# A change to a kernel

A Trainium2 kernel in Tile for eight cores. Each change is traced through the code before it is run; then its result is given, and at the end why.

## The inputs

From the reference program:

~~~python
kernel_name = 'mk_decoder_postln_d1_seqx_r8_f8f59e'
~~~

The reference program's inputs, by name, type and shape, before any split over the cores:

~~~text
x: bfloat16 [16, 100, 128]
ctx_1024: bfloat16 [16, 1444, 128]
fside_Bx16_0: bfloat16 [16, 16]
L0_attn_g_norm: bfloat16 [128]
L0_attn_w_qkv: bfloat16 [128, 384]
L0_attn_b_qkv: bfloat16 [384]
L0_attn_w_proj: bfloat16 [128, 128]
L0_attn_b_proj: bfloat16 [128]
L0_xattn_ln1_w: bfloat16 [128]
L0_xattn_ln1_b: bfloat16 [128]
L0_xattn_ln2_w: bfloat16 [128]
L0_xattn_ln2_b: bfloat16 [128]
L0_xattn_Wq: bfloat16 [128, 1024]
L0_xattn_Wkv: bfloat16 [128, 2048]
L0_xattn_Wout: bfloat16 [1024, 128]
L0_ffn_w_q: bfloat16 [128, 2048]
L0_ffn_bn_gamma: bfloat16 [2048]
L0_ffn_bn_beta: bfloat16 [2048]
L0_ffn_keys: bfloat16 [8, 32, 2, 128]
L0_ffn_down_embed: bfloat16 [1024, 128]
L0_ffn_up_embed: bfloat16 [1024, 128]
~~~

## The kernel

This version passes the check below.

~~~python
import ml_dtypes
import numpy as np
import concourse.bass as bass
from concourse import mybir
F = mybir.ActivationFunctionType
A = mybir.AluOpType
X = mybir.AxisListType.X
f32 = mybir.dt.float32
bf = mybir.dt.bfloat16
SH = ("core_a", "core_b", "hbm")
B, S, D, H, DH, C = 2, 100, 128, 16, 64, 1444
NC = 12
CR = [128] * 11 + [36]
BIG = 2.0 ** 60
LN3 = 1.0986122886681098
NT = B * S
NU = 13
NP = NU * 16
def input_shard_spec():
    return {
        "x": (SH, None, None),
        "ctx_1024": (SH, None, None),
        "fside_Bx16_0": (SH, None),
    }
def _consts():
    half = D // 2
    inv = (1.0 / np.power(np.float32(10000.0), np.arange(half, dtype=np.float32) / np.float32(half))).astype(np.float32)
    ang = (np.arange(S, dtype=np.float32)[:, None] * inv[None]).astype(np.float64)
    c = np.round(np.cos(ang)).T
    s = np.round(np.sin(ang)).T
    cosT = np.concatenate([c, c], 0)
    sinT = np.concatenate([-s, s], 0)
    ident = np.eye(D)
    c0 = np.eye(D)
    c0[0, :] = -1.0
    c0[0, 0] = 0.0
    pack = np.concatenate([ident, c0, cosT, cosT, sinT, sinT], 1).astype(ml_dtypes.bfloat16)
    k = np.arange(128)[:, None] % 64
    r2 = (k == np.arange(64)[None]).astype(np.float32)
    i = np.arange(1024)[None] // 32
    j = np.arange(1024)[None] % 32
    sel = (k == i).astype(np.float32) + (k == 32 + j).astype(np.float32)
    m = (np.arange(128)[:, None] % 16 == np.arange(16)[None]).astype(np.float32)
    pack2 = np.concatenate([r2, sel, m], 1).astype(ml_dtypes.bfloat16)
    return pack, pack2
def kernel(tc, ins, outs):
    nc = tc.nc
    V, G, AC, PE, SP = nc.vector, nc.gpsimd, nc.scalar, nc.tensor, nc.sync
    ins = {k: v[(slice(None),) * len(v.shape)] for k, v in ins.items()}
    out = outs[0][:, :, :]
    p1, p2 = _consts()
    cst = nc.inline_tensor(p1, name="cpack")
    cst2 = nc.inline_tensor(p2, name="cpack2")
    from contextlib import ExitStack
    with ExitStack() as es:
        cp = es.enter_context(tc.sbuf_pool(name="const", bufs=1))
        wk = es.enter_context(tc.sbuf_pool(name="work", bufs=2))
        ep = es.enter_context(tc.sbuf_pool(name="epool", bufs=4))
        psc = es.enter_context(tc.psum_pool(name="psc", bufs=2))
        pm = es.enter_context(tc.psum_pool(name="pm", bufs=2))
        es2 = ExitStack()
        pu = es2.enter_context(tc.psum_pool(name="pu", bufs=1))
        kept = {}
        def T(shape, dt, name):
            if name not in kept:
                kept[name] = cp.tile(shape, dt, name=name)
            return kept[name]
        def mm(o, l, r, start=True, stop=True, **k):
            return PE.matmul(o, lhsT=l, rhs=r, start=start, stop=stop, **k)
        AC.preload_act_table_set("natural_log_exp_and_others")
        xs = T([S, B, D], bf, "xs")
        SP.dma_start(out=xs[:], in_=ins["x"].rearrange("b s d -> s b d"))
        cpk = T([D, 656], bf, "cpk")
        SP.dma_start(out=cpk[:], in_=cst[:, :])
        ident, c0, rope = cpk[:, 0:128], cpk[:, 128:256], cpk[:, 256:656]
        wqkv = T([D, 384], bf, "wqkv")
        SP.dma_start(out=wqkv[:], in_=ins["L0_attn_w_qkv"])
        vr = T([37, D], bf, "vr")
        for i, n in enumerate(["L0_attn_g_norm", "L0_xattn_ln1_w", "L0_xattn_ln1_b", "L0_xattn_ln2_w", "L0_xattn_ln2_b"]):
            (AC if i < 3 else SP).dma_start(out=vr[i : i + 1, :], in_=ins[n].unsqueeze(0))
        ctxs = []
        def load_ctx(b):
            ct = T([128, NC, D], bf, f"ctx{b}")
            for lo, hi in ((0, 6), (6, 11)):
                SP.dma_start(out=ct[:, lo:hi, :], in_=ins["ctx_1024"][b, lo * 128 : hi * 128, :].rearrange("(c p) d -> p c d", p=128))
            SP.dma_start(out=ct[0:36, 11, :], in_=ins["ctx_1024"][b, 1408:1444, :])
            ctxs.append(ct)
        bqkv = T([128, 384], bf, "bqkv")
        V.memset(bqkv[:], 0.0)
        G.dma_start(out=bqkv[0:1, :], in_=ins["L0_attn_b_qkv"].unsqueeze(0))
        G.dma_start(out=vr[5:21, :], in_=ins["L0_ffn_bn_gamma"].rearrange("(r d) -> r d", d=D))
        G.dma_start(out=vr[21:37, :], in_=ins["L0_ffn_bn_beta"].rearrange("(r d) -> r d", d=D))
        load_ctx(0)
        wproj = T([D, D], bf, "wproj")
        SP.dma_start(out=wproj[:], in_=ins["L0_attn_w_proj"])
        bproj = T([S, D], bf, "bproj")
        G.dma_start(out=bproj[:], in_=ins["L0_attn_b_proj"].unsqueeze(0).broadcast_to([S, D]))
        fb = T([128, B * H], bf, "fb")
        G.dma_start(out=fb[:], in_=ins["fside_Bx16_0"].rearrange("b h -> (b h)").unsqueeze(0).broadcast_to([128, B * H]))
        wkv = T([D, 2048], bf, "wkv")
        SP.dma_start(out=wkv[:, 0:1024], in_=ins["L0_xattn_Wkv"][:, 0:1024])
        wq = T([D, 1024], bf, "wq")
        SP.dma_start(out=wq[:], in_=ins["L0_xattn_Wq"])
        SP.dma_start(out=wkv[:, 1024:2048], in_=ins["L0_xattn_Wkv"][:, 1024:2048])
        wout = T([D, 8, D], bf, "wout")
        SP.dma_start(out=wout[:], in_=ins["L0_xattn_Wout"].rearrange("(c p) d -> p c d", p=128))
        load_ctx(1)
        wfq = T([D, 2048], bf, "wfq")
        SP.dma_start(out=wfq[:], in_=ins["L0_ffn_w_q"])
        keys = T([D, 4, D], bf, "keys")
        SP.dma_start(out=keys[:], in_=ins["L0_ffn_keys"].rearrange("h k p d -> (h k p) d").rearrange("(c r) d -> r c d", r=128))
        cpk2 = T([D, 1104], bf, "cpk2")
        SP.dma_start(out=cpk2[:], in_=cst2[:, :])
        R2, SEL, SM = cpk2[:, 0:64], cpk2[:, 64:1088], cpk2[:, 1088:1104]
        down = T([D, 8, D], bf, "down")
        SP.dma_start(out=down[:], in_=ins["L0_ffn_down_embed"].rearrange("(c p) d -> p c d", p=128))
        up = T([D, 8, D], bf, "up")
        SP.dma_start(out=up[:], in_=ins["L0_ffn_up_embed"].rearrange("(c p) d -> p c d", p=128))
        SMx = T([128, 16, 32], bf, "SMx")
        epsA = T([128, 1], f32, "epsA")
        V.memset(epsA[:], 1e-6)
        epsL = T([128, 1], f32, "epsL")
        V.memset(epsL[:], 1e-5)
        epsQ = T([128, 1], f32, "epsQ")
        V.memset(epsQ[:], 1e-10)
        ones = T([128, S], bf, "ones")
        V.memset(ones[:], 1.0)
        def rstd(dst, src, eps, scale=1.0):
            t = wk.tile(list(src.shape), f32, name="lnv", tag="lnv")
            n = src.shape[0]
            AC.activation(t[:], src, F.Ln, bias=eps[0:n, :], scale=scale)
            AC.activation(dst, t[:], F.Exp, scale=-0.5)
        def stats(src, n):
            st = wk.tile([n, 6], f32, name="st6", tag="st6")
            mv = wk.tile([n, 2], f32, name="mv2", tag="mv2")
            V.bn_stats(st[:], src)
            V.bn_aggr(mv[:], st[:])
            return mv
        vp = psc.tile([128, 37], bf, name="vp", tag="sc")
        PE.transpose(vp[:], vr[:], ident[0:37, 0:37])
        vc = T([128, 37], f32, "vc")
        V.tensor_copy(vc[:], vp[:])
        gn, l1w, l1b, l2w, l2b = (vc[:, i : i + 1] for i in range(5))
        gam, bet = vc[:, 5:21], vc[:, 21:37]
        base = T([S, B, D], f32, "base")
        x1 = T([S, B, D], f32, "x1")
        lnT = T([128, B, S], bf, "lnT")
        asc = LN3 / float(np.sqrt(np.float32(D)))
        wsw = T([D, 2, D], bf, "wsw")
        bsw = T([128, 2, D], bf, "bsw")
        wv4, bv4 = wqkv[:, 0:256].rearrange("p (i k) -> p i k", i=2), bqkv[:, 0:256].rearrange("p (i k) -> p i k", i=2)
        for t in range(2):
            G.tensor_copy(bsw[:, :, t * 64 : t * 64 + 64], bv4[:, :, 64 - t * 64 : 128 - t * 64])
            G.tensor_copy(wsw[:, :, t * 64 : t * 64 + 64], wv4[:, :, 64 - t * 64 : 128 - t * 64])
        def self_attn(b):
            slots = [(pu, "u0"), (pu, "u1")] if b == 0 else [(pm, "m"), (pm, "m")]
            turn = [0]
            def pt(shape, dt, name):
                pool, tag = slots[turn[0] % 2]
                turn[0] += 1
                return pool.tile(shape, dt, name=name, tag=tag)
            ssq = wk.tile([S, 1], f32, name="ssq", tag="ssq")
            junk = wk.tile([S, D], f32, name="junk", tag="junk")
            xb = xs[:, b, :]
            V.scalar_tensor_tensor(junk[:], xb, 1.0, xb, A.mult, A.mult, accum_out=ssq[:])
            yield
            rs = wk.tile([S, 1], f32, name="rs", tag="rs")
            rstd(rs[:], ssq[:], epsA, 1.0 / D)
            yield
            dhi = wk.tile([S, S], bf, name="dhi", tag="dhi")
            dlo = wk.tile([S, S], bf, name="dlo", tag="dlo")
            V.tensor_scalar(dhi[:], ident[0:S, 0:S], rs[:], None, A.mult)
            V.scalar_tensor_tensor(dlo[:], ident[0:S, 0:S], rs[:], dhi[:], A.mult, A.subtract)
            yield
            hps = pt([128, S], f32, "hps")
            mm(hps[:], xb, dhi[:], True, False)
            mm(hps[:], xb, dlo[:], False, True)
            yield
            hh = wk.tile([128, S], bf, name="hh", tag="hh")
            hl = wk.tile([128, S], bf, name="hl", tag="hl")
            V.tensor_scalar(hh[:], hps[:], gn, None, A.mult)
            V.scalar_tensor_tensor(hl[:], hps[:], gn, hh[:], A.mult, A.subtract)
            yield
            qk = pt([128, 4, S], f32, "qk")
            for i in range(4):
                o = qk[:, i, :]
                w, wb = (wqkv[:, i * 128 : i * 128 + 128], bqkv[:, i * 128 : i * 128 + 128]) if i < 2 else (wsw[:, i - 2], bsw[:, i - 2])
                mm(o, wb, ones[:], i == 0, False, skip_group_check=True)
                mm(o, w, hh[:], False, False, skip_group_check=True)
                mm(o, w, hl[:], False, i == 3, skip_group_check=True)
            vps = pt([S, D], f32, "vps")
            mm(vps[:], ones[:], bqkv[:, 256:384], True, False)
            mm(vps[:], hh[:], wqkv[:, 256:384], False, False)
            mm(vps[:], hl[:], wqkv[:, 256:384], False, True)
            yield
            t1 = wk.tile([128, 4, S], f32, name="t1", tag="t1")
            qr = wk.tile([128, 2, S], f32, name="qr", tag="qr")
            V.tensor_tensor(t1[:], qk[:], rope.rearrange("p (i s) -> p i s", s=S), A.mult)
            V.tensor_tensor(qr[:], t1[:, 0:2], t1[:, 2:4], A.add)
            yield
            vsb = wk.tile([S, D], bf, name="vsb", tag="vsb")
            AC.copy(vsb[:], vps[:])
            sps = pt([S, S], f32, "sps")
            mm(sps[:], qr[:, 0, :], qr[:, 1, :])
            yield
            mx = wk.tile([S, 1], f32, name="mx", tag="mx")
            V.tensor_reduce(mx[:], sps[:], axis=X, op=A.max)
            nmx = wk.tile([S, 1], f32, name="nmx", tag="nmx")
            V.tensor_scalar(nmx[:], mx[:], -asc, None, A.mult)
            yield
            ee = wk.tile([S, S], bf, name="ee", tag="ee")
            esum = wk.tile([S, 1], f32, name="esum", tag="esum")
            AC.activation(ee[:], sps[:], F.Exp, bias=nmx[:], scale=asc, accum_out=esum[:])
            yield
            etp = pt([S, S], bf, "etp")
            PE.transpose(etp[:], ee[:], ident[0:S, 0:S])
            yield
            et = wk.tile([S, S], bf, name="et", tag="et")
            V.tensor_copy(et[:], etp[:])
            ers = wk.tile([S, 1], f32, name="ers", tag="ers")
            V.reciprocal(ers[:], esum[:])
            yield
            ops = pt([128, S], f32, "ops")
            mm(ops[:], vsb[:], et[:])
            yield
            oT = wk.tile([128, S], bf, name="oT", tag="oT")
            V.tensor_copy(oT[:], ops[:])
            yield
            yps = pt([S, D], f32, "yps")
            mm(yps[:], oT[:], wproj[:])
            yield
            G.tensor_tensor(base[:, b, :], xb, xb, A.add)
            G.tensor_tensor(base[:, b, :], base[:, b, :], bproj[:], A.add)
            pre = wk.tile([S, D], f32, name="pre", tag="pre")
            V.scalar_tensor_tensor(pre[:], yps[:], ers[:], base[:, b, :], A.mult, A.add)
            yield
            mv = stats(pre[:], S)
            yield
            r2 = wk.tile([S, 1], f32, name="r2", tag="r2")
            rstd(r2[:], mv[:, 1:2], epsQ, 1.0 + 1e-5)
            yield
            xh = wk.tile([S, D], bf, name="xh", tag="xh")
            V.tensor_scalar(xh[:], pre[:], mv[:, 0:1], r2[:], A.subtract, A.mult)
            yield
            ltp = pt([128, S], bf, "ltp")
            PE.transpose(ltp[:], xh[:], ident[0:S, 0:S])
            yield
            V.tensor_scalar(lnT[:, b, :], ltp[:], l2w, l2b, A.mult, A.add)
            yield
            late.append((b, pre, mv))
        late = []
        def make_x1():
            b, pre, mv = late.pop(0)
            r1 = wk.tile([S, 1], f32, name="r1", tag="r1")
            rstd(r1[:], mv[:, 1:2], epsL)
            G.tensor_scalar(x1[:, b, :], pre[:], mv[:, 0:1], r1[:], A.subtract, A.mult)
        zs, zTs = [], []
        def ctx_norm(b):
            st = wk.tile([128, NC, 6], f32, name="cst6", tag="cst6")
            V.memset(st[:], 1.0)
            for c in range(NC):
                r = CR[c]
                V.bn_stats(st[0:r, c, :], ctxs[b][0:r, c, :])
                yield
            mu = wk.tile([128, NC], f32, name="cmu", tag="cmu")
            dm = wk.tile([128, NC], f32, name="cdm", tag="cdm")
            m2 = wk.tile([128, NC], f32, name="cm2", tag="cm2")
            V.tensor_tensor(mu[:], st[:, :, 1], st[:, :, 4], A.add)
            V.tensor_tensor(dm[:], st[:, :, 1], st[:, :, 4], A.subtract)
            V.tensor_tensor(m2[:], st[:, :, 2], st[:, :, 5], A.add)
            yield
            V.scalar_tensor_tensor(dm[:], dm[:], 32.0, dm[:], A.mult, A.mult)
            V.tensor_scalar(mu[:], mu[:], 0.5, None, A.mult)
            V.tensor_tensor(m2[:], m2[:], dm[:], A.add)
            rc = wk.tile([128, NC], f32, name="rc", tag="rc")
            yield
            rstd(rc[:], m2[:], epsL, 1.0 / D)
            yield
            nm = wk.tile([128, NC], f32, name="cnm", tag="cnm")
            V.scalar_tensor_tensor(nm[:], mu[:], -1.0, rc[:], A.mult, A.mult)
            z = T([128, NC, D], bf, f"z{b}")
            zT = T([128, NC, D], bf, f"zT{b}")
            G.memset(z[:, 11, :], 0.0)
            G.memset(zT[:, 11, :], 0.0)
            def apply(eng, cc):
                r = CR[cc]
                eng.tensor_scalar(z[0:r, cc, :], ctxs[b][0:r, cc, :], mu[0:r, cc : cc + 1], rc[0:r, cc : cc + 1], A.subtract, A.mult)
            if b == 1:
                for cc in range(NC):
                    apply(V if cc % 2 else G, cc)
                    if cc % 2:
                        yield
            for g in range(3):
                p = psc.tile([128, 4, D], bf, name="zp", tag="sc") if b == 0 else pm.tile([128, 4, D], bf, name="zpm", tag="m")
                for c in range(4):
                    cc = g * 4 + c
                    r = CR[cc]
                    if b == 0 and cc >= 8:
                        apply(G, cc)
                    elif b == 0 and cc in (1, 3, 6):
                        AC.activation(z[0:r, cc, :], ctxs[b][0:r, cc, :], F.Identity, bias=nm[0:r, cc : cc + 1], scale=rc[0:r, cc : cc + 1])
                    elif b == 0:
                        apply(V, cc)
                    PE.transpose(p[:, c, 0:r], z[0:r, cc, :], ident[0:r, 0:r])
                    yield
                if g < 2:
                    AC.copy(zT[:, g * 4 : g * 4 + 4, :], p[:])
                else:
                    AC.copy(zT[:, 8:11, :], p[:, 0:3, :])
                    AC.copy(zT[:, 11, 0:36], p[:, 3, 0:36])
            G.memset(z[:, 0:11, 0:1], 1.0)
            G.memset(z[0:36, 11, 0:1], 1.0)
            zs.append(z)
            zTs.append(zT)
        dw = T([128, D], bf, "dw")
        AT = T([128, D], bf, "AT")
        wkT = T([128, 8, D], bf, "wkT")
        wv2 = T([128, 1024], bf, "wv2")
        f1 = T([128, B, 8], f32, "f1")
        f0 = T([128, B, 8], f32, "f0")
        kpad = T([128, 8, 2, 4, 32], bf, "kpad")
        kp2 = T([128, 8, 2, 4, 32], bf, "kp2")
        ktc = T([128, 2, 8, 32], bf, "ktc")
        ktg = T([128, 2, 8, 32], f32, "ktg")
        beh = T([128, 16, 2], bf, "beh")
        b0 = T([128, 8], f32, "b0")
        dnT = T([128, 1024], bf, "dnT")
        def prep_small():
            G.tensor_scalar(dw[:], ident, l1w, None, A.mult)
            fbv = fb[:].rearrange("p (b c t) -> p b c t", b=B, t=2)
            for t in range(2):
                sl = slice(t * 64, t * 64 + 64)
                G.tensor_copy(f0[sl], fbv[sl, :, :, t])
                G.tensor_scalar(f1[sl], fbv[sl, :, :, t], 1.0, None, A.add)
            G.tensor_scalar(AT[:], c0, l1w, None, A.mult)
            G.tensor_copy(AT[:, 0:1], l1b)
        def prep_wk():
            p = psc.tile([128, 8, D], f32, name="wkp", tag="sc")
            for c in range(8):
                mm(p[:, c, :], wkv[:, c * 128 : c * 128 + 128], dw[:])
            for g in range(2):
                AC.copy(wkT[:, g * 4 : g * 4 + 4, :], p[:, g * 4 : g * 4 + 4, :])
                yield
        def prep_wv():
            for g in range(2):
                p = pm.tile([128, 512], f32, name="wvp", tag="m")
                mm(p[:], AT[:], wkv[:, 1024 + g * 512 : 1536 + g * 512])
                V.tensor_copy(wv2[:, g * 512 : g * 512 + 512], p[:])
        def prep_dn():
            p = psc.tile([128, 1024], bf, name="dp", tag="sc")
            for c in range(8):
                PE.transpose(p[:, c * 128 : c * 128 + 128], down[:, c, :], ident)
            AC.copy(dnT[:], p[:])
        def prep_keys():
            G.memset(kpad[:], 0.0)
            G.memset(kp2[:], 0.0)
            p = pm.tile([128, 512], bf, name="kp", tag="m")
            for c in range(4):
                PE.transpose(p[:, c * 128 : c * 128 + 128], keys[:, c, :], ident)
            pv = p[:].rearrange("p (h k t) -> p h k t", k=32, t=2)
            for t in range(2):
                V.tensor_copy(ktc[:, t], pv[:, :, :, t])
                for r in range(2):
                    G.tensor_copy(kpad[:, :, t, 2 * r + t, :], ktc[:, t])
                G.tensor_tensor(ktg[:, t], ktc[:, t], gam[:, t * 8 : t * 8 + 8].unsqueeze(2).broadcast_to([128, 8, 32]), A.mult)
            G.tensor_copy(beh[:, :, 0], bet)
            G.tensor_tensor(beh[:, :, 1], bet, beh[:, :, 0], A.subtract)
            p = pm.tile([128, 8, 2], f32, name="b0p", tag="m")
            for h in range(8):
                for t in range(2):
                    mm(p[:, h], kpad[:, h, t].rearrange("p a k -> p (a k)"), beh[:, t * 8 + h], h == 0 and t == 0, h == 7 and t == 1, skip_group_check=True)
            V.tensor_reduce(b0[:], p[:], axis=X, op=A.add)
        x2 = T([S, B, D], f32, "x2")
        x2T = T([128, NT], bf, "x2T")
        qTf = T([128, 16, NP], bf, "qTf")
        G.memset(qTf[:, :, NT:NP], 0.0)
        bst = T([128, B, 16, 6], f32, "bst")
        gT = T([128, 8, NP], bf, "gT")
        G.memset(gT[:, :, NT:NP], 0.0)
        qzs = [T([128, 4, 2, S], bf, f"qz{i}") for i in range(4)]
        for i in range(4):
            (V if i == 0 else G).memset(qzs[i][:], 0.0)
        def make_q(b, g):
            qz = qzs[b * 2 + g]
            first = b == 0 and g == 0
            for k in range(2):
                p = pm.tile([128, 2, S], f32, name="qp", tag="m")
                for c in range(2):
                    cc = g * 4 + k * 2 + c
                    mm(p[:, c, :], wq[:, cc * 128 : cc * 128 + 128], lnT[:, b, :])
                for c in range(2):
                    for t in range(2):
                        cc = g * 4 + k * 2 + c
                        sl = slice(t * 64, t * 64 + 64)
                        if first and k == 1:
                            AC.activation(qz[sl, k * 2 + c, t, :], p[sl, c, :], F.Identity, bias=f0[sl, b, cc : cc + 1], scale=f1[sl, b, cc : cc + 1])
                        else:
                            V.tensor_scalar(qz[sl, k * 2 + c, t, :], p[sl, c, :], f1[sl, b, cc : cc + 1], f0[sl, b, cc : cc + 1], A.mult, A.add)
            qq = wk.tile([128, 2, 4 * S], bf, name="qq", tag="qq", bufs=4)
            for k in range(2):
                p2 = pm.tile([128, 2, 2 * S], f32, name="qp2", tag="m")
                for c in range(2):
                    mm(p2[:, c, :], wkT[:, g * 4 + k * 2 + c, :], qz[:, k * 2 + c].rearrange("p t s -> p (t s)"))
                if first and k == 1:
                    AC.copy(qq[:, k, :], p2[:].rearrange("p c s -> p (c s)"))
                else:
                    V.tensor_copy(qq[:, k, :], p2[:].rearrange("p c s -> p (c s)"))
            return qq
        def segment(b, g, qq, hooks):
            U = [pu.tile([128, 400], f32, name=f"U{t}", tag=f"u{t}") for t in range(2)]
            Es = []
            def av(c):
                for t in range(2):
                    mm(U[t][:], zs[b][:, c, :], Es[c][:, t, :], c == 0, c == NC - 1)
            for c in range(NC):
                sc = psc.tile([128, 2, 512], f32, name="sc", tag="sc")
                for t in range(2):
                    mm(sc[:, t, 0:400], zTs[b][:, c, :], qq[:, t, :])
                E = ep.tile([128, 2, 400], bf, name="E", tag="E")
                AC.activation(E[:], sc[:, :, 0:400], F.Exp, scale=DH ** -0.5)
                Es.append(E)
                if c > 1:
                    av(c - 2)
                if c in hooks:
                    hooks[c]()
            av(NC - 2)
            av(NC - 1)
            Us = [wk.tile([128, 400], bf, name=f"Us{t}", tag=f"Us{t}") for t in range(2)]
            V.tensor_copy(Us[0][:], U[0][:])
            AC.copy(Us[1][:], U[1][:])
            return Us
        rdens = T([S, B * 2, 8], f32, "rdens")
        def seg_out(b, g, Us):
            den = pm.tile([S, 8], f32, name="den", tag="m")
            for j in range(8):
                t, c = j // 4, j % 4
                mm(den[:, j : j + 1], Us[t][:, c * S : c * S + S], ident[:, 0:1], skip_group_check=True)
            rden = rdens[:, b * 2 + g, :]
            V.reciprocal(rden, den[:])
            O = pm.tile([S, 8, DH], f32, name="O", tag="m")
            for j in range(8):
                t, c = j // 4, j % 4
                h = g * 8 + j
                mm(O[:, j, :], Us[t][:, c * S : c * S + S], wv2[:, h * DH : h * DH + DH], skip_group_check=True)
            onorm = wk.tile([S, 8, DH], bf, name="onorm", tag="onorm")
            V.tensor_tensor(onorm[:], O[:], rden.unsqueeze(2).broadcast_to([S, 8, DH]), A.mult)
            oTp = pm.tile([128, 4, S], bf, name="oTp", tag="m")
            of = onorm[:].rearrange("s h e -> s (h e)")
            for c in range(4):
                PE.transpose(oTp[:, c, :], of[:, c * 128 : c * 128 + 128], ident[0:S, 0:S])
            oT2 = wk.tile([128, 4, S], bf, name="oT2", tag="oT2", bufs=3)
            V.tensor_copy(oT2[:], oTp[:])
            return oT2
        def batch_out(b, oT2s, again=False):
            y = pm.tile([S, D], f32, name="y", tag="m")
            for c in range(8):
                mm(y[:], oT2s[c // 4][:, c % 4, :], wout[:, c, :], c == 0, c == 7)
            pre2 = wk.tile([S, D], f32, name="pre2", tag="pre2")
            V.tensor_tensor(pre2[:], y[:], x1[:, b, :], A.add)
            mv = stats(pre2[:], S)
            r1 = wk.tile([S, 1], f32, name="r1", tag="r1")
            rstd(r1[:], mv[:, 1:2], epsL)
            x2b = wk.tile([S, D], bf, name="x2b", tag="x2b")
            V.tensor_scalar(x2b[:], pre2[:], mv[:, 0:1], r1[:], A.subtract, A.mult)
            G.tensor_scalar(x2[:, b, :], pre2[:], mv[:, 0:1], r1[:], A.subtract, A.mult)
            xp = pm.tile([128, S], bf, name="xp", tag="m")
            PE.transpose(xp[:], x2b[:], ident[0:S, 0:S])
            V.tensor_copy(x2T[:, b * S : b * S + S], xp[:])
            if b == 1:
                AC.preload_act_table_set("gelu_apprx_tanh_and_others")
            def fq(g, pool, tag):
                p = pool.tile([128, 4, S], f32, name="fq", tag=tag)
                for c in range(4):
                    cc = g * 4 + c
                    mm(p[:, c, :], wfq[:, cc * 128 : cc * 128 + 128], x2T[:, b * S : b * S + S], c == 0, c == 3, skip_group_check=True)
                for c in range(4):
                    V.bn_stats(bst[:, b, g * 4 + c, :], p[:, c, :])
                AC.copy(qTf[:, g * 4 : g * 4 + 4, b * S : b * S + S], p[:])
            def gelu(g):
                p = psc.tile([128, 2, 512], f32, name="gp", tag="sc")
                for c in range(4):
                    cc = g * 4 + c
                    mm(p[:, c // 2, (c % 2) * NT : (c % 2) * NT + NT], dnT[:, cc * 128 : cc * 128 + 128], x2T[:], c % 2 == 0, c % 2 == 1, skip_group_check=True)
                AC.activation(gT[:, g * 4 : g * 4 + 4, 0:NT].rearrange("p (a c) s -> p a c s", a=2), p[:, :, 0:400].rearrange("p a (c s) -> p a c s", s=NT), F.Gelu_apprx_tanh)
            if b == 0 or again:
                for g in range(4):
                    fq(g, pm, "m")
            if b == 1 and not again:
                fq(0, pm, "m")
                fq(1, pm, "m")
                fq(2, pu, "u0")
                fq(3, pu, "u1")
            if b == 1:
                gelu(0)
                gelu(1)
                AC.preload_act_table_set("natural_log_exp_and_others")
        def run(g):
            for _ in g:
                pass
        def chain(*gs):
            for g in gs:
                yield from g
        a0, a1 = self_attn(0), self_attn(1)
        cn0, cn1 = ctx_norm(0), ctx_norm(1)
        prep_small()
        G.tensor_copy(SMx[:], SM.unsqueeze(2).broadcast_to([128, 16, 32]))
        fill = chain(cn0, prep_wk())
        ET = mybir.EngineType
        with tc.manual_schedule(engines={ET.PE, ET.DVE, ET.Activation}):
            for step, _ in enumerate(a0):
                if step >= 5:
                    next(fill, None)
                    next(fill, None)
            run(fill)
            qqs = {(0, 0): make_q(0, 0)}
            make_x1()
        def take(g, n):
            for _ in range(n):
                next(g, None)
        def h_q(b, g):
            qqs[b, g] = make_q(b, g)
        oT = {}
        def h_out(b, g, Us):
            oT[b, g] = seg_out(b, g, Us)
        hk = {0: lambda: h_q(0, 1)}
        for c in range(1, 11):
            hk[c] = lambda: (take(a1, 3), take(cn1, 2))
        U00 = segment(0, 0, qqs[0, 0], hk)
        run(a1)
        make_x1()
        hk = {c: (lambda: take(cn1, 2)) for c in range(2, 12)}
        hk[0] = prep_wv
        hk[1] = lambda: h_out(0, 0, U00)
        hk[4] = lambda: h_q(1, 0)
        hk[8] = lambda: (run(cn1), h_q(1, 1))
        U01 = segment(0, 1, qqs[0, 1], hk)
        U10 = segment(1, 0, qqs[1, 0], {1: lambda: h_out(0, 1, U01), 4: lambda: batch_out(0, [oT[0, 0], oT[0, 1]])})
        U11 = segment(1, 1, qqs[1, 1], {1: lambda: h_out(1, 0, U10)})
        with tc.manual_schedule(engines={mybir.EngineType.Activation}):
            h_out(1, 1, U11)
            prep_dn()
            batch_out(1, [oT[1, 0], oT[1, 1]])
        def safe_segment(b, g):
            Us = [wk.tile([128, 400], bf, name=f"Us{t}", tag=f"Us{t}") for t in range(2)]
            zTf = zTs[b][:].rearrange("p c s -> p (c s)")
            for j in range(8):
                t, c = j // 4, j % 4
                q = qqs[b, g][:, t, c * S : c * S + S]
                s0 = psc.tile([S, 2, 512], f32, name="s0", tag="sc")
                s1 = pm.tile([S, 512], f32, name="s1", tag="m")
                for k in range(2):
                    mm(s0[:, k, :], q, zTf[:, k * 512 : k * 512 + 512])
                mm(s1[:], q, zTf[:, 1024:1536])
                m3 = wk.tile([S, 2], f32, name="m3", tag="m3")
                V.tensor_reduce(m3[:, 0:1], s0[:].rearrange("p a b -> p (a b)"), axis=X, op=A.max)
                V.tensor_reduce(m3[:, 1:2], s1[:, 0 : C - 1024], axis=X, op=A.max)
                mx = wk.tile([S, 1], f32, name="mxs", tag="mxs")
                V.tensor_reduce(mx[:], m3[:], axis=X, op=A.max)
                V.tensor_scalar(mx[:], mx[:], -(DH ** -0.5), None, A.mult)
                Eq = wk.tile([S, 1536], bf, name="Eq", tag="Eq")
                V.memset(Eq[:, 1408:1536], 0.0)
                AC.activation(Eq[:, 0:1024], s0[:].rearrange("p a b -> p (a b)"), F.Exp, bias=mx[:], scale=DH ** -0.5)
                AC.activation(Eq[:, 1024:C], s1[:, 0 : C - 1024], F.Exp, bias=mx[:], scale=DH ** -0.5)
                Et = wk.tile([128, NC, S], bf, name="Et", tag="Et")
                for k in range(3):
                    ep4 = pm.tile([128, 4, S], bf, name="ep4", tag="m")
                    for i in range(4):
                        PE.transpose(ep4[:, i, :], Eq[:, (k * 4 + i) * 128 : (k * 4 + i) * 128 + 128], ident[0:S, 0:S])
                    V.tensor_copy(Et[:, k * 4 : k * 4 + 4, :], ep4[:])
                u = pm.tile([128, S], f32, name="us", tag="m")
                for k in range(NC):
                    mm(u[:], zs[b][:, k, :], Et[:, k, :], k == 0, k == NC - 1)
                V.tensor_copy(Us[t][:, c * S : c * S + S], u[:])
            return Us
        loc = T([128, 33], f32, "loc")
        G.memset(loc[:], 0.0)
        ok = wk.tile([S, B * 16], f32, name="ok", tag="ok")
        rdf = rdens[:].rearrange("p a b -> p (a b)")
        V.tensor_scalar(ok[:], rdf, 1e-30, None, A.is_ge)
        ok2 = wk.tile([S, B * 16], f32, name="ok2", tag="ok2")
        V.scalar_tensor_tensor(ok2[:], rdf, 1e25, ok[:], A.is_le, A.mult, accum_out=loc[0:S, 32:33])
        prep_keys()
        es2.close()
        psx = es.enter_context(tc.psum_pool(name="psx", bufs=1))
        def ffn():
            bv = bst[:].rearrange("p b c (e k) -> p b c e k", k=3)
            sq = wk.tile([128, B, 16, 2], f32, name="sq", tag="sq")
            mcp = wk.tile([128, B, 16, 2], f32, name="mcp", tag="mcp")
            V.tensor_copy(mcp[:], bv[:, :, :, :, 1])
            mf, sf = mcp[:].rearrange("p b c e -> p (b c e)"), sq[:].rearrange("p b c e -> p (b c e)")
            V.scalar_tensor_tensor(sf, mf, 50.0, mf, A.mult, A.mult)
            V.tensor_tensor(sq[:], sq[:], bv[:, :, :, :, 2], A.add)
            V.tensor_reduce(loc[:, 0:16], mcp[:].rearrange("p b c e -> p c b e"), axis=mybir.AxisListType.XY, op=A.add)
            V.tensor_reduce(loc[:, 16:32], sq[:].rearrange("p b c e -> p c b e"), axis=mybir.AxisListType.XY, op=A.add)
            every = T([128, 8, 33], f32, "every")
            with tc.collective(replica_groups=[list(range(8))], shared_outs=[every[:]], sems=1) as cc:
                (recv,) = cc.sems
                cc.remote_dma_broadcast_einops(every[:], loc[:], remote_sem=recv, repeat="R p f -> S p R f")
                cc.wait_inc(recv, 16, acquire=[every[:]])
            tot = T([128, 33], f32, "tot")
            V.tensor_reduce(tot[:], every[:].rearrange("p r c -> p c r"), axis=X, op=A.add)
            msq = T([128, 16], f32, "msq")
            V.scalar_tensor_tensor(msq[:], tot[:, 0:16], 1.0 / 1024.0, tot[:, 0:16], A.mult, A.mult)
            var = T([128, 16], f32, "var")
            V.scalar_tensor_tensor(var[:], tot[:, 16:32], 1.0 / 1600.0, msq[:], A.mult, A.subtract)
            rb = T([128, 16], f32, "rb")
            rstd(rb[:], var[:], epsL)
            nmh = T([128, 16, 2], bf, "nmh")
            V.tensor_scalar(nmh[:, :, 0], tot[:, 0:16], -1.0 / 32.0, None, A.mult)
            V.scalar_tensor_tensor(nmh[:, :, 1], tot[:, 0:16], -1.0 / 32.0, nmh[:, :, 0], A.mult, A.subtract)
            kpv = kp2[:].rearrange("p h t (r u) k -> p t u h r k", u=2)
            rbb = [rb[:, t * 8 : t * 8 + 8].unsqueeze(2).broadcast_to([128, 8, 32]) for t in range(2)]
            V.tensor_tensor(kpv[:, 0, 0], ktg[:, 0].unsqueeze(2).broadcast_to([128, 8, 2, 32]), rb[:, 0:8].unsqueeze(2).unsqueeze(3).broadcast_to([128, 8, 2, 32]), A.mult)
            G.tensor_tensor(kp2[:, :, 1, 3, :], ktg[:, 1], rbb[1], A.mult)
            V.tensor_tensor(kp2[:, :, 1, 1, :], ktg[:, 1], rbb[1], A.mult)
            kpf = kp2[:].rearrange("p h t a k -> p h t (a k)")
            bsp = pm.tile([128, 8, 2], f32, name="bsp", tag="m")
            for h in range(8):
                for t in range(2):
                    mm(bsp[:, h], kpf[:, h, t], nmh[:, t * 8 + h], h == 0 and t == 0, h == 7 and t == 1, skip_group_check=True)
            sTs = []
            for q in range(4):
                if q % 2 == 0:
                    sT = psc.tile([128, 2, NP], f32, name="sT", tag="sc")
                else:
                    sT = psx.tile([128, 2, NP], f32, name="sTx", tag="x") if q == 1 else pm.tile([128, 2, NP], f32, name="sTm", tag="m")
                sTs.append(sT)
                for j in range(2):
                    h = q * 2 + j
                    for t in range(2):
                        mm(sT[:, j], kpf[:, h, t], qTf[:, t * 8 + h, :], j == 0 and t == 0, j == 1 and t == 1, skip_group_check=True)
            bs = T([128, 8], f32, "bs")
            V.tensor_reduce(bs[:], bsp[:], axis=X, op=A.add)
            V.tensor_tensor(bs[:], bs[:], b0[:], A.add)
            hib = T([128, 8, NP], bf, "hib")
            hl = T([128, NU, 8, 16], bf, "hl")
            for h in range(8):
                o = sTs[h // 2][:, h % 2]
                AC.activation(hib[:, h], o, F.Identity, bias=bs[:, h : h + 1])
            for h in range(8):
                o = sTs[h // 2][:, h % 2]
                u16 = lambda a: a.rearrange("p (u j) -> p u j", j=16)
                V.scalar_tensor_tensor(hl[64:128, :, h, :], u16(o[64:128]), bs[64:128, h : h + 1], u16(hib[64:128, h]), A.add, A.subtract)
                G.tensor_copy(hl[0:64, :, h, :], u16(hib[0:64, h]))
            def tok(u):
                return 16 * u
            def hu(u):
                return hl[:, u].rearrange("p h j -> p (h j)")
            top = T([128, NU, 2, 8], f32, "top")
            prod = T([128, NU, 20], f32, "prod")
            t8 = T([128, NU, 8], f32, "t8")
            am = T([128, NU], f32, "am")
            thr = T([128, NU], f32, "thr")
            d8 = T([128, NU, 8], f32, "d8")
            zz = T([128, NU], f32, "zz")
            tb = T([128, NU], f32, "tb")
            rz = T([128, NU], f32, "rz")
            xs0 = T([128, NU, 2, 32], f32, "xs0")
            ex = T([128, NU, 32], f32, "ex")
            ey = T([128, NU, 32], bf, "ey")
            exn = T([128, NU, 32], bf, "exn")
            def sums(lo, hi):
                sr = pm.tile([128, 8, 64], f32, name="sr", tag="m")
                for u in range(lo, hi):
                    mm(sr[:, u - lo, :], hu(u), R2, skip_group_check=True)
                return sr
            def maxes(lo, a, b, sr):
                for u in range(a, b):
                    for t in range(2):
                        V.max(top[:, u, t, :], sr[:, u - lo, t * 32 : t * 32 + 32])
            def pairs(lo, hi):
                k = hi - lo
                tx, ty = top[:, lo:hi, 0, :], top[:, lo:hi, 1, :]
                bc = lambda a, i, n: a[:, :, i : i + 1].broadcast_to([128, k, n])
                G.tensor_tensor(prod[:, lo:hi, 0:8], bc(tx, 0, 8), ty, A.add)
                G.tensor_tensor(prod[:, lo:hi, 8:12], bc(tx, 1, 4), ty[:, :, 0:4], A.add)
                G.tensor_tensor(
                    prod[:, lo:hi, 12:16].rearrange("p u (a b) -> p u a b", b=2),
                    tx[:, :, 2:4].unsqueeze(3).broadcast_to([128, k, 2, 2]),
                    ty[:, :, 0:2].unsqueeze(2).broadcast_to([128, k, 2, 2]),
                    A.add,
                )
                G.tensor_tensor(prod[:, lo:hi, 16:20], tx[:, :, 4:8], bc(ty, 0, 4), A.add)
            def top_b(lo, hi, sr):
                k = hi - lo
                s8 = t8[:, lo:hi]
                V.tensor_reduce(am[:, lo:hi], top[:, lo:hi, :, 0:8:7], axis=mybir.AxisListType.XY, op=A.max, apply_absolute_value=True)
                for u in range(lo, hi):
                    V.max(t8[:, u, :], prod[:, u, :])
                V.scalar_tensor_tensor(thr[:, lo:hi], am[:, lo:hi], -(2.0 ** -20), s8[:, :, 7], A.mult, A.add)
                V.tensor_tensor(d8[:, lo:hi], s8, s8[:, :, 0:1].broadcast_to([128, k, 8]), A.subtract)
                V.tensor_scalar(tb[:, lo:hi], thr[:, lo:hi], -BIG, 1.0, A.mult, A.add)
                V.tensor_tensor(xs0[:, lo:hi], sr[:, 0:k, :].rearrange("p u (t k) -> p u t k", t=2), top[:, lo:hi, :, 0:1].broadcast_to([128, k, 2, 32]), A.subtract)
            def exps(lo, hi):
                AC.activation(d8[:, lo:hi], d8[:, lo:hi], F.Exp)
                AC.activation(ex[:, lo:hi], xs0[:, lo:hi, 0], F.Exp)
                AC.activation(ey[:, lo:hi], xs0[:, lo:hi, 1], F.Exp)
            def top_c(lo, hi):
                k = hi - lo
                V.tensor_reduce(zz[:, lo:hi], d8[:, lo:hi], axis=X, op=A.add)
                V.reciprocal(rz[:, lo:hi], zz[:, lo:hi])
                G.tensor_tensor(exn[:, lo:hi], ex[:, lo:hi], rz[:, lo:hi].unsqueeze(2).broadcast_to([128, k, 32]), A.mult)
            wgt = T([128, 8, NP], bf, "wgt")
            sds, pes, Ws, SXs, wts = {}, {}, {}, {}, {}
            v3 = lambda a: a.rearrange("p (i j) -> p i j", j=32)
            def u_sd(u, n=1):
                if u % 3 == 2:
                    sd = psx.tile([128, 2, 512], f32, name="sdx", tag="x")
                else:
                    sd = psc.tile([128, 2, 512], f32, name="sd", tag="sc")
                for t in list(range(2)) * n:
                    mm(sd[:, t, :], hu(u), SEL[:, t * 512 : t * 512 + 512])
                sds[u] = sd[:].rearrange("p a b -> p (a b)")
            def u_mask(u):
                pe = ep.tile([128, 1024], bf, name="pe", tag="pe", bufs=6)
                AC.activation(pe[:], sds[u], F.Relu, bias=tb[:, u : u + 1], scale=BIG)
                pes[u] = pe
            def u_sx(u):
                SX = ep.tile([128, 16, 32], bf, name="SX", tag="SX", bufs=5)
                (V if u in (3, 5, 7, 9) else G).tensor_tensor(SX[:], SMx[:], exn[:, u].unsqueeze(1).broadcast_to([128, 16, 32]), A.mult)
                SXs[u] = SX
            def u_w(u):
                W = ep.tile([128, 1024], bf, name="W", tag="W")
                V.tensor_tensor(v3(W[:]), v3(pes[u][:]), ey[:, u].unsqueeze(1).broadcast_to([128, 32, 32]), A.min)
                Ws[u] = W
            def u_mm(u):
                wt = pm.tile([128, 8, 16], f32, name="wt", tag="m")
                for i in range(32):
                    r = i % 4 * 32
                    mm(wt[r : r + 32, i // 4, :], Ws[u][:, i * 32 : i * 32 + 32], SXs[u][:, :, i], skip_group_check=True)
                wts[u] = wt
            def u_gate(u):
                o, gt = wgt[:, :, 16 * u : 16 * u + 16], gT[:, :, 16 * u : 16 * u + 16]
                V.tensor_tensor(o, wts[u][:], gt, A.mult)
            lasts = []
            def tail(b):
                fo = psc.tile([S, D], f32, name="fo", tag="sc")
                for c in range(8):
                    mm(fo[:], wgt[:, c, b * S : b * S + S], up[:, c, :], c == 0, c == 7)
                yield
                pre3 = wk.tile([S, D], f32, name="pre3", tag="pre3")
                V.tensor_tensor(pre3[:], fo[:], x2[:, b, :], A.add)
                yield
                mv = stats(pre3[:], S)
                yield
                r1 = wk.tile([S, 1], f32, name="r1", tag="r1")
                rstd(r1[:], mv[:, 1:2], epsL)
                yield
                x3 = T([S, D], bf, f"x3_{b}")
                lasts.append(V.tensor_scalar(x3[:], pre3[:], mv[:, 0:1], r1[:], A.subtract, A.mult))
                yield
            def send(b):
                allx = T([S, 8, D], bf, f"allx{b}")
                with tc.collective(replica_groups=[list(range(8))], shared_outs=[allx[:]], sems=1) as cc:
                    (recv,) = cc.sems
                    cc.remote_dma_broadcast_einops(allx[:], kept[f"x3_{b}"][:], remote_sem=recv, repeat="R p f -> S p R f")
                    cc.wait_inc(recv, 16, acquire=[allx[:]])
                SP.dma_start(out=out.rearrange("(r b) s d -> b s r d", b=B)[b], in_=allx[:])
            t0 = tail(0)
            with tc.manual_schedule(engines={ET.PE, ET.DVE, ET.Activation, ET.Pool}):
                s0 = sums(0, 3)
                s1 = sums(3, 8)
                u_sd(0, 2)
                maxes(0, 0, 3, s0)
                pairs(0, 3)
                maxes(3, 3, 6, s1)
                top_b(0, 3, s0)
                u_mask(0)
                exps(0, 3)
                s2 = sums(8, 13)
                u_sd(1, 2)
                u_sd(2)
                maxes(3, 6, 8, s1)
                pairs(3, 8)
                top_c(0, 3)
                u_sx(0)
                u_mask(1)
                maxes(8, 8, 11, s2)
                top_b(3, 8, s1)
                u_mask(2)
                exps(3, 8)
                u_sd(3, 2)
                maxes(8, 11, 13, s2)
                pairs(8, 13)
                u_sx(1)
                u_w(0)
                top_c(3, 8)
                u_sx(2)
                u_mask(3)
                u_sd(4, 2)
                u_mm(0)
                u_mask(4)
                u_sd(5, 2)
                u_w(1)
                u_mask(5)
                u_mm(1)
                u_gate(0)
                u_sd(6, 2)
                u_mask(6)
                top_b(8, 13, s2)
                u_w(2)
                exps(8, 13)
                u_mm(2)
                u_gate(1)
                u_sx(3)
                u_w(3)
                u_sx(4)
                u_mm(3)
                top_c(8, 13)
                for u in range(3, 13):
                    if u + 4 < 13:
                        u_sd(u + 4)
                        u_mask(u + 4)
                    if u > 3:
                        u_w(u)
                    if u >= 10:
                        next(t0)
                    if 4 < u + 2 < 13:
                        u_sx(u + 2)
                    if u > 3:
                        u_mm(u)
                    u_gate(u - 1)
                    if u in (8, 11):
                        next(t0)
                send(0)
                u_gate(12)
                t1 = tail(1)
                next(t1)
                for _ in t1:
                    pass
            send(1)
            return lasts[-1]
        last = ffn()
        goodb = T([128, 1], bf, "goodb")
        V.tensor_copy(goodb[:], kept["tot"][:, 32:33])
        cnt = pm.tile([1, 1], f32, name="cnt", tag="m")
        mm(cnt[:], goodb[:], ones[:, 0:1])
        flag = T([1, 1], mybir.dt.int32, "flag")
        V.tensor_copy(flag[:], cnt[:])
        loads, vals = nc.values_load_multi_w_load_instructions(flag[0:1, 0:1])
        for ld in loads:
            tc.add_manual_dep(ld.ins, last.ins.name, mybir.DependencyInfo(mybir.DependencyClass.NoSync, mybir.DependencyReason.DATA), reason="load the flag after the last row norm")
        with tc.If(vals[0] != 8 * S * B * 16):
            for b in range(B):
                for g in range(2):
                    h_out(b, g, safe_segment(b, g))
                batch_out(b, [oT[b, 0], oT[b, 1]], True)
            ffn()
~~~

## The check

Each version is built for the chip and then run in the instruction-level simulator with its race detector on. The run must end, and the outputs must be finite and agree with the reference within bounds. A version can fail by a data race, a semaphore race, a deadlock, NaN or inf, wrong values, a read of memory that it has not written, or a refusal by the build. The simulator fills memory that was never written with NaN and refuses most reads of bytes that still belong to an earlier tile. Tile gives a tile its slot at its first write; tiles of one tag take their slots in the order in which the code first writes them, while other ready work may be reordered; a deadlock over slots is found when the kernel is built.

## Change 1, to the kernel above

~~~diff
--- before.py
+++ after.py
@@ -317,7 +317,11 @@
         wkT = T([128, 8, D], bf, "wkT")
         wv2 = T([128, 1024], bf, "wv2")
         f1 = T([128, B, 8], f32, "f1")
-        f0 = T([128, B, 8], f32, "f0")
+        f0 = T([128, 8, B, 2], bf, "f0")
+        G.memset(f0[:], 0.0)
+        wqT = T([128, 8, D], bf, "wqT")
+        cb = T([128, 8, B, 2], f32, "cb")
+        Ah = {(b, g): T([128, 8, D], bf, f"A{b}{g}") for b in range(B) for g in range(2)}
         kpad = T([128, 8, 2, 4, 32], bf, "kpad")
         kp2 = T([128, 8, 2, 4, 32], bf, "kp2")
         ktc = T([128, 2, 8, 32], bf, "ktc")
@@ -330,17 +334,40 @@
             fbv = fb[:].rearrange("p (b c t) -> p b c t", b=B, t=2)
             for t in range(2):
                 sl = slice(t * 64, t * 64 + 64)
-                G.tensor_copy(f0[sl], fbv[sl, :, :, t])
+                G.tensor_copy(f0[sl, :, :, t], fbv[sl, :, :, t].rearrange("p b c -> p c b"))
                 G.tensor_scalar(f1[sl], fbv[sl, :, :, t], 1.0, None, A.add)
             G.tensor_scalar(AT[:], c0, l1w, None, A.mult)
             G.tensor_copy(AT[:, 0:1], l1b)
-        def prep_wk():
-            p = psc.tile([128, 8, D], f32, name="wkp", tag="sc")
+        def prep_wq():
+            p = pm.tile([128, 8, D], bf, name="wqp", tag="m")
             for c in range(8):
-                mm(p[:, c, :], wkv[:, c * 128 : c * 128 + 128], dw[:])
-            for g in range(2):
-                AC.copy(wkT[:, g * 4 : g * 4 + 4, :], p[:, g * 4 : g * 4 + 4, :])
-                yield
+                PE.transpose(p[:, c, :], wq[:, c * 128 : c * 128 + 128], ident)
+            AC.copy(wqT[:], p[:])
+        def prep_wk(g):
+            p = pm.tile([128, 4, D], f32, name="wkp", tag="m")
+            for c in range(4):
+                mm(p[:, c, :], wkv[:, (g * 4 + c) * 128 : (g * 4 + c) * 128 + 128], dw[:])
+            (AC.copy if g == 0 else V.tensor_copy)(wkT[:, g * 4 : g * 4 + 4, :], p[:])
+        def prep_f(b, g):
+            wqs = wk.tile([128, 4, D], bf, name="wqs", tag="wqs")
+            G.tensor_tensor(wqs[:], wqT[:, g * 4 : g * 4 + 4, :], f1[:, b, g * 4 : g * 4 + 4].unsqueeze(2).broadcast_to([128, 4, D]), A.mult)
+            return wqs
+        def prep_A(b, g, wqs, k):
+            p = pm.tile([128, 4, D], f32, name="Ap", tag="m")
+            for c in range(2):
+                for t in range(2):
+                    sl = slice(t * 64, t * 64 + 64)
+                    mm(p[:, c * 2 + t, :], wqs[sl, k * 2 + c, :], wkT[sl, g * 4 + k * 2 + c, :], skip_group_check=True)
+            o = Ah[b, g][:, k * 4 : k * 4 + 4, :]
+            if b == 0 and g == 0 and k == 0:
+                AC.copy(o, p[:])
+            else:
+                V.tensor_copy(o, p[:])
+        def prep_cb():
+            p = pm.tile([128, 8, B * 2], f32, name="cbp", tag="m")
+            for c in range(8):
+                mm(p[:, c, :], wkT[:, c, :], f0[:, c].rearrange("p b t -> p (b t)"), skip_group_check=True)
+            V.tensor_copy(cb[:].rearrange("p c b t -> p c (b t)"), p[:])
         def prep_wv():
             for g in range(2):
                 p = pm.tile([128, 512], f32, name="wvp", tag="m")
@@ -377,35 +404,31 @@
         bst = T([128, B, 16, 6], f32, "bst")
         gT = T([128, 8, NP], bf, "gT")
         G.memset(gT[:, :, NT:NP], 0.0)
-        qzs = [T([128, 4, 2, S], bf, f"qz{i}") for i in range(4)]
-        for i in range(4):
-            (V if i == 0 else G).memset(qzs[i][:], 0.0)
         def make_q(b, g):
-            qz = qzs[b * 2 + g]
             first = b == 0 and g == 0
+            qq = wk.tile([128, 2, 4 * S], bf, name="qq", tag="qq", bufs=4)
+            ps = [pm.tile([128, 4, S], f32, name="qp", tag="m") for _ in range(2)]
+            if first:
+                for k in range(2):
+                    for c in range(2):
+                        for t in range(2):
+                            mm(ps[k][:, c * 2 + t, :], wkT[:, k * 2 + c, :], f0[:, k * 2 + c, 0, t : t + 1].broadcast_to([128, S]), c + t == 0, False, skip_group_check=True)
+                yield
             for k in range(2):
-                p = pm.tile([128, 2, S], f32, name="qp", tag="m")
-                for c in range(2):
-                    cc = g * 4 + k * 2 + c
-                    mm(p[:, c, :], wq[:, cc * 128 : cc * 128 + 128], lnT[:, b, :])
-                for c in range(2):
-                    for t in range(2):
-                        cc = g * 4 + k * 2 + c
-                        sl = slice(t * 64, t * 64 + 64)
-                        if first and k == 1:
-                            AC.activation(qz[sl, k * 2 + c, t, :], p[sl, c, :], F.Identity, bias=f0[sl, b, cc : cc + 1], scale=f1[sl, b, cc : cc + 1])
-                        else:
-                            V.tensor_scalar(qz[sl, k * 2 + c, t, :], p[sl, c, :], f1[sl, b, cc : cc + 1], f0[sl, b, cc : cc + 1], A.mult, A.add)
-            qq = wk.tile([128, 2, 4 * S], bf, name="qq", tag="qq", bufs=4)
-            for k in range(2):
-                p2 = pm.tile([128, 2, 2 * S], f32, name="qp2", tag="m")
-                for c in range(2):
-                    mm(p2[:, c, :], wkT[:, g * 4 + k * 2 + c, :], qz[:, k * 2 + c].rearrange("p t s -> p (t s)"))
-                if first and k == 1:
-                    AC.copy(qq[:, k, :], p2[:].rearrange("p c s -> p (c s)"))
+                for j in range(4):
+                    mm(ps[k][:, j, :], Ah[b, g][:, k * 4 + j, :], lnT[:, b, :], not first and j == 0, j == 3, skip_group_check=True)
+                o = qq[:, k, :].rearrange("p (j s) -> p j s", s=S)
+                if first:
+                    (AC.copy if k else V.tensor_copy)(o, ps[k][:])
                 else:
-                    V.tensor_copy(qq[:, k, :], p2[:].rearrange("p c s -> p (c s)"))
-            return qq
+                    V.tensor_tensor(
+                        o.rearrange("p (c t) s -> p c t s", t=2),
+                        ps[k][:].rearrange("p (c t) s -> p c t s", t=2),
+                        cb[:, g * 4 + k * 2 : g * 4 + k * 2 + 2, b, :].unsqueeze(3).broadcast_to([128, 2, 2, S]),
+                        A.add,
+                    )
+            qqs[b, g] = qq
+            yield
         def segment(b, g, qq, hooks):
             U = [pu.tile([128, 400], f32, name=f"U{t}", tag=f"u{t}") for t in range(2)]
             Es = []
@@ -504,36 +527,51 @@
         cn0, cn1 = ctx_norm(0), ctx_norm(1)
         prep_small()
         G.tensor_copy(SMx[:], SM.unsqueeze(2).broadcast_to([128, 16, 32]))
-        fill = chain(cn0, prep_wk())
         ET = mybir.EngineType
+        qqs = {}
+        q00 = make_q(0, 0)
         with tc.manual_schedule(engines={ET.PE, ET.DVE, ET.Activation}):
             for step, _ in enumerate(a0):
-                if step >= 5:
-                    next(fill, None)
-                    next(fill, None)
-            run(fill)
-            qqs = {(0, 0): make_q(0, 0)}
-            make_x1()
+                if step == 8:
+                    prep_wq()
+                    prep_wk(0)
+                    w00 = prep_f(0, 0)
+                if step == 13:
+                    prep_A(0, 0, w00, 0)
+                if step == 16:
+                    prep_A(0, 0, w00, 1)
+                if step == 18:
+                    next(q00)
+                for _ in range(0 if step < 5 else 1 if step in (15, 16, 17) else 2):
+                    next(cn0, None)
+            run(cn0)
+            run(q00)
         def take(g, n):
             for _ in range(n):
                 next(g, None)
+        def h_A(b, g):
+            w = prep_f(b, g)
+            for k in range(2):
+                prep_A(b, g, w, k)
         def h_q(b, g):
-            qqs[b, g] = make_q(b, g)
+            run(make_q(b, g))
         oT = {}
         def h_out(b, g, Us):
             oT[b, g] = seg_out(b, g, Us)
-        hk = {0: lambda: h_q(0, 1)}
-        for c in range(1, 11):
+        hk = {0: lambda: prep_wk(1), 1: lambda: (make_x1(), prep_cb()), 2: lambda: h_A(0, 1)}
+        for c in range(3, 12):
             hk[c] = lambda: (take(a1, 3), take(cn1, 2))
-        U00 = segment(0, 0, qqs[0, 0], hk)
+        U00 = segment(0, 0, qqs[0, 0], {**hk, 6: lambda: (h_q(0, 1), hk[6]())})
         run(a1)
         make_x1()
-        hk = {c: (lambda: take(cn1, 2)) for c in range(2, 12)}
-        hk[0] = prep_wv
-        hk[1] = lambda: h_out(0, 0, U00)
-        hk[4] = lambda: h_q(1, 0)
-        hk[8] = lambda: (run(cn1), h_q(1, 1))
-        U01 = segment(0, 1, qqs[0, 1], hk)
+        hk1 = {c: (lambda: take(cn1, 2)) for c in range(2, 12)}
+        hk1[0] = prep_wv
+        hk1[1] = lambda: h_out(0, 0, U00)
+        hk1[3] = lambda: h_A(1, 0)
+        hk1[5] = lambda: (h_q(1, 0), take(cn1, 2))
+        hk1[7] = lambda: (h_A(1, 1), take(cn1, 2))
+        hk1[9] = lambda: (run(cn1), h_q(1, 1))
+        U01 = segment(0, 1, qqs[0, 1], hk1)
         U10 = segment(1, 0, qqs[1, 0], {1: lambda: h_out(0, 1, U01), 4: lambda: batch_out(0, [oT[0, 0], oT[0, 1]])})
         U11 = segment(1, 1, qqs[1, 1], {1: lambda: h_out(1, 0, U10)})
         with tc.manual_schedule(engines={mybir.EngineType.Activation}):
~~~

### Trace

1. The diff in order.
 - f0 becomes bf16 `[128, 8, B, 2]`, zeroed by G. New SBUF: wqT, cb, and four Ah tiles `A{b}{g}`.
 - prep_small: the f0 copy goes to `f0[sl, :, :, t]`.
 - New prep_wq, prep_wk(g), prep_f, prep_A and prep_cb. Their PSUM tiles are in pm tag "m" (two slots); wkp leaves psc tag "sc".
 - make_q becomes a generator with two "m" tiles; the qz tiles and their memsets go.
 - The prologue drives prep work and q00 by step number inside manual_schedule; make_x1 moves to a hook.
 - Hooks: h_A is new; hk and hk1 are separate dictionaries.

2. f0. `G.memset(f0[:], 0.0)` precedes `G.tensor_copy(f0[sl, :, :, t], ...)`; t=0 fills partitions 0–63 of column 0 and t=1 fills 64–127 of column 1. The source is `[64, 2, 8]` permuted to `[64, 8, 2]`, matching `[64, 8, B]`. The other half of each column stays zero, so a K=128 product with wkT picks out one head. Tile orders the memset and copies by their overlap. Closed.

3. Algebra. wqT[ch, c, d] is the transposed wq chunk; wqs scales it by f1 per channel. prep_A forms sum over 64 channels of wqs[ch, dq]·wkT[ch, dctx], hence A[dq, dctx]; `mm(ps[k][:, j, :], Ah[...], lnT)` contracts dq. The bias part is wkT times f0, added through cb or through the opening matmuls. For k=1, g=1, c=1: chunk 4+2+1 = 7, j = 2 or 3, Ah index 6 or 7. The output order (k, c, t, s) is the old qq order. Values agree apart from bf16 rounding.

4. Banks. wqp is 8·128·2 = 2048 B, wkp and Ap are 4·128·4 = 2048 B, qp is 1600 B, cbp is 128 B: each fits one bank. psc 4 + pm 2 + pu 2 = 8 banks, unchanged.

5. Accumulation in q00. Opening matmuls have start at `c + t == 0`, so only j=0 clears the bank; j=1,2,3 find clear bits and overwrite. Later `not first and j == 0` is False, so the Ah products add. Does another start land in these banks in between? After step 18 a0 writes only pu and cn0 only psc, so none does. For other calls j=0 starts and the rest overwrite. Consistent with the zero-region rule.

6. Generator counts. a0 yields 21 times, steps 0–20, so 8, 13, 16 and 18 are all reached. cn0 has 27 yields; 16 steps from 5 give 13·2 + 3 = 29 calls, and `run(cn0)` is then empty. `run(q00)` comes after a0 ends, so lnT[:, 0] is written. Exhausting a0 appends to late, which hook 1 pops before a1 finishes. Closed.

7. Hooks. prep_wk(1) is at hook 0, prep_cb at 1 and h_A(0,1) at 2, so both halves of wkT are written before cb reads them. `hk[6]` inside the lambda resolves to the dictionary hk, not rebound now that the second is hk1; `{**hk, 6: ...}` is a copy, so there is no recursion. qqs[0,1] is set before segment 2 uses it. a1 gets 9·3 = 27 calls for 21 yields, before h_q(1,0).

8. Slots: can two simultaneous qp tiles close a cycle? At hook 6, a1 holds sps, whose Exp is coded later, but the Exp depends on nothing from qp1. At segment 2's hook 5, cn1 has 18+2+2 = 22 calls spent (15 statistics, 6 apply, one transpose), so zpm is partly written. Its remaining transposes depend on z and need no new slot; PE is not under manual_schedule there, so they may go ahead of qp1. No cycle appears. In the prologue's fixed order wqp, wkp, Ap, Ap, qp, qp are each released by an earlier-issued copy.

9. Operands. The stride-zero f0 column is a moving operand of 100 columns in SBUF. prep_f runs on G over SBUF only. V's tensor_tensor has one PSUM and one SBUF input. SBUF grows by 2 + 8 + 2 KiB, less 6.25 KiB of qz. Nothing is refused here.

10. prep_A's matmuls. `sl = slice(t * 64, t * 64 + 64)` makes both operands start at partition 0 for t=0 and 64 for t=1. The Trainium skill states that the row tile follows the operands' start partition, so these are row tiles (0,0) and (64,0) with K=64. The outputs `p[:, c * 2 + t, :]` are bytes 0–511, 512–1023, 1024–1535 and 1536–2047 of one bank, all four quadrants.

11. Does anything keep the t=0 and t=1 matmuls apart? They are adjacent on PE with no instruction between them. The skill's PSUM page says different row tiles may not write one bank at the same time, that software must synchronise them, and that such a pair in one bank × quadrant raised the collision error; disjoint columns do not help. The tensor-engine page says matmuls on distinct row groups run concurrently, starts about 4 ns apart. In-order issue and completion therefore do not prevent overlap.

12. Could Tile add the wait? Two PE instructions on one tile get queue order only, which is enough except across row tiles; the safe form gives each row tile its own PSUM tile. Here both share p. First trip (b=0, g=0, k=0): j=0 on rows 0–63, j=1 on rows 64–127, same bank. Middle trip c=1: j=2 follows j=1, crossing again. Last trip (1,1,k=1): the same pattern, eight calls in all. The old make_q put the 64-partition halves in qz zero padding and always ran K=128, so no such pair stood there; the other matmuls begin at partition 0.

13. Weighing: f0 zeroing, slot cycles, flags and values close. The unordered pair of row tiles in one PSUM bank stands on every schedule and is met first at step 13 of the prologue. The forecast is a PSUM bank conflict reported as a data race; the remaining doubt is whether the detector models row-tile concurrency.

Verdict before the run: it fails with a data race (chance of passing: 17 in 100).

### Result

The version failed with a data race.

~~~text
concourse.bass_interp.WorkerRaceCondition: Worker process crashed during simulation: 1 (exit code 1), 2 (exit code 1), 3 (exit code 1), 4 (exit code 1), 5 (exit code 1), 6 (exit code 1), 7 (exit code 1), 8 (exit code 1)
Worker 1 raised bass_rust.PsumBankConflict: PSUM bank conflict (core 0): PE WRITE(Ap_335) and the earlier PE WRITE(Ap_335) both use PSUM bank 4, partitions 0-31, and nothing orders them: the earlier instruction is PE instruction #69 and engine PE is only synchronized with PE instructions through #63. PSUM collision: two Tensor Engine matmuls from different row tiles (stationary operands at SBUF partitions 0 and 64, tiling mode 64x128) write the same PSUM bank quadrant (partitions 0-127 and 0-127) without ordering. The PE array runs different row tiles of one tiling mode concurrently; on trn2 t [cut]
Prior Instruction I-336 :  PE Matmult out=[dt.float32@Ap_335_set:[[512, 128], [1, 128]]] in=[dt.bfloat16@wkT_185_set:[[1024, 64], [1, 128]], dt.bfloat16@wqs_292_set:[[512, 64], [1, 128]]] start_tensor_calc=True stop_tensor_calc=True tile_size=(64, 128) tile_position=(0, 0) ldweights=False  layer=timed_kernel
Current Instruction I-337 :  PE Matmult out=[dt.float32@Ap_335_set+128:[[512, 128], [1, 128]]] in=[dt.bfloat16@wkT_185_set+65536:[[1024, 64], [1, 128]], dt.bfloat16@wqs_292_set+32768:[[512, 64], [1, 128]]] start_tensor_calc=True stop_tensor_calc=True tile_size=(64, 128) tile_position=(64, 0) ldweights=False  layer=timed_kernel
Prior Instruction Traceback:
File "kernel.py", line 540, in kernel
prep_A(0, 0, w00, 0)
File "kernel.py", line 360, in prep_A
mm(p[:, c * 2 + t, :], wqs[sl, k * 2 + c, :], wkT[sl, g * 4 + k * 2 + c, :], skip_group_check=True)
File "kernel.py", line 69, in mm
return PE.matmul(o, lhsT=l, rhs=r, start=start, stop=stop, **k)
~~~

## Trying a fix

Step 12 of the trace found this: the pair it names in the first trip is I-336 and I-337, both writing Ap_335 in PSUM bank 4 from tile positions (0, 0) and (64, 0), PE synchronized only through #63. A repair must make each product span all 128 rows.

~~~diff
--- before.py
+++ after.py
@@ -317,5 +317,6 @@
         wkT = T([128, 8, D], bf, "wkT")
         wv2 = T([128, 1024], bf, "wv2")
-        f1 = T([128, B, 8], f32, "f1")
+        f1 = T([128, B, 8, 2], f32, "f1")
+        V.memset(f1[:], 0.0)
         f0 = T([128, 8, B, 2], bf, "f0")
         G.memset(f0[:], 0.0)
@@ -336,5 +337,5 @@
                 sl = slice(t * 64, t * 64 + 64)
                 G.tensor_copy(f0[sl, :, :, t], fbv[sl, :, :, t].rearrange("p b c -> p c b"))
-                G.tensor_scalar(f1[sl], fbv[sl, :, :, t], 1.0, None, A.add)
+                G.tensor_scalar(f1[sl, :, :, t], fbv[sl, :, :, t], 1.0, None, A.add)
             G.tensor_scalar(AT[:], c0, l1w, None, A.mult)
             G.tensor_copy(AT[:, 0:1], l1b)
@@ -350,6 +351,11 @@
             (AC.copy if g == 0 else V.tensor_copy)(wkT[:, g * 4 : g * 4 + 4, :], p[:])
         def prep_f(b, g):
-            wqs = wk.tile([128, 4, D], bf, name="wqs", tag="wqs")
-            G.tensor_tensor(wqs[:], wqT[:, g * 4 : g * 4 + 4, :], f1[:, b, g * 4 : g * 4 + 4].unsqueeze(2).broadcast_to([128, 4, D]), A.mult)
+            wqs = wk.tile([128, 4, 2, D], bf, name="wqs", tag="wqs")
+            G.tensor_tensor(
+                wqs[:],
+                wqT[:, g * 4 : g * 4 + 4, :].unsqueeze(2).broadcast_to([128, 4, 2, D]),
+                f1[:, b, g * 4 : g * 4 + 4, :].unsqueeze(3).broadcast_to([128, 4, 2, D]),
+                A.mult,
+            )
             return wqs
         def prep_A(b, g, wqs, k):
@@ -357,6 +363,5 @@
             for c in range(2):
                 for t in range(2):
-                    sl = slice(t * 64, t * 64 + 64)
-                    mm(p[:, c * 2 + t, :], wqs[sl, k * 2 + c, :], wkT[sl, g * 4 + k * 2 + c, :], skip_group_check=True)
+                    mm(p[:, c * 2 + t, :], wqs[:, k * 2 + c, t, :], wkT[:, g * 4 + k * 2 + c, :], skip_group_check=True)
             o = Ah[b, g][:, k * 4 : k * 4 + 4, :]
             if b == 0 and g == 0 and k == 0:
~~~

Padding f1 with zeros gives one full-height stationary operand per head, so all eight prep_A calls use K=128 at partition 0 and no row tiles remain; the sums gain only zeros. PSUM slots stay as they were. The two wqs buffers grow by 2 KiB together, and the Pool product doubles. The remaining risk is a fault hidden behind the early crash: bf16 rounding of Ah, or a race in a later hook. That risk looks modest. Chance of passing: 80 in 100.

The patched version passed the check.

The pass confirms that no pair of row tiles is left in `prep_A`, and that the padded `f1` gives values within bounds. It is a cure: every product in `prep_A` has K=128, and no wait between the matmuls is needed. It gives up the overlap of the two K=64 row tiles. "A repair must make each product span all 128 rows" is false: a PSUM tile for each row tile would also do. The patched version was not run on a chip.

## Why change 1 failed

The rule is on the skill's PSUM page: two TensorE writes from different row tiles of one tiling mode into one bank × quadrant must be ordered by software. Queue order leaves them free to overlap. Before the change the zeros in `qz` let one K=128 product serve both heads of a chunk, so no row tiles arose.

On a chip the failing version would be at fault too: the PSUM page measured error 1004 for such pairs at 4 or more fp32 columns per matmul, and these write 128.

The trace in hindsight. The forecast was right, and steps 10 to 12 decided it. Recounted: 21 yields in a0, 27 in cn0 against 29 calls, 22 calls of cn1 before the second segment's `h_q(1, 0)`, and eight `prep_A` calls; all hold. Step 13's doubt, "whether the detector models row-tile concurrency", is settled: it does. The build bears out step 8's finding that no slot cycle closes, since a deadlock over slots is found when the kernel is built. What the failing version computes past the conflict was not run. The patched version keeps the new `make_q`, its flags, the bias terms and the hooks, and it ran to the end with values within bounds, in line with steps 2, 3, 5 and 7.

To carry over. When a change makes matmuls whose operands start in different row tiles, for example by splitting a 128-partition contraction, check that those of one tiling mode do not write one PSUM bank × quadrant without a wait or an explicit drain between them. Disjoint columns of one tile do not separate them.
